# A change to a kernel

A Trainium2 kernel in raw Bass. Each change is traced through the code before it is run; then its result is given, and at the end why.

## The inputs

From the reference program:

~~~python
kernel_name = 'mk_xattn_ffn_d2_seqx_r4_0936c1'
~~~

The reference program's inputs, by name, type and shape:

~~~text
x: float32 [4, 512, 512]
ctx_2048: float32 [4, 1601, 512]
mask_BxS2_ik0: int32 [4, 1601]
L0_xattn_wq: float32 [512, 512]
L0_xattn_bq: float32 [512]
L0_xattn_wkv: float32 [1024, 512]
L0_xattn_bkv: float32 [1024]
L0_xattn_wp: float32 [512, 512]
L0_xattn_bp: float32 [512]
L0_ffn_W1: float32 [2048, 512]
L0_ffn_W2: float32 [512, 2048]
L1_xattn_Wq: float32 [512, 512]
L1_xattn_bq: float32 [512]
L1_xattn_Wk: float32 [512, 512]
L1_xattn_bk: float32 [512]
L1_xattn_Wv: float32 [512, 512]
L1_xattn_bv: float32 [512]
L1_xattn_Wo: float32 [512, 512]
L1_xattn_bo: float32 [512]
L1_xattn_ln_gamma: float32 [512]
L1_xattn_ln_beta: float32 [512]
L1_xattn_residual_scale: float32 []
L1_ffn_W_up: float32 [512, 512]
L1_ffn_W_down: float32 [512, 512]
L1_ffn_W_gate: float32 [8, 512]
L1_ffn_W_expert: float32 [512, 512]
~~~

## The kernel

This version passes the check below. Parts that the changes do not touch are left out, as marked.

~~~python
from contextlib import ExitStack
from itertools import chain
import concourse.bass as bass
from concourse import mybir
F32 = mybir.dt.float32
F32R = mybir.dt.float32r
BF16 = mybir.dt.bfloat16
I32 = mybir.dt.int32
ALU = mybir.AluOpType
ACT = mybir.ActivationFunctionType
AX = mybir.AxisListType
P = 128
B, S, D, T, H, FF, NE = 4, 512, 512, 1601, 16, 2048, 8
DH = D // H
KT = D // P
# ... lines 16 to 19 left out
TT = -(-T // P)
TP = T + T % 2
TROWS = [min(P, T - P * i) for i in range(TT)]
# ... lines 23 to 28 left out
class Banks:
    def __init__(self, slots):
        self.slots, self.at, self.where = slots, -1, {}
        self.free, self.taken, self.turn = {s: None for s in slots}, {s: 0 for s in slots}, 0
    def take(self, key, among=None):
# ... lines 34 to 36 left out
        self.where[key] = self.at
# ... lines 38 to 40 left out
class Chain:
    def __init__(self, sem):
        self.sem, self.n = sem, 0
    def after(self, instruction):
        instruction.then_inc(self.sem, 1)
        self.n += 1
# ... lines 47 to 52 stand in the diff
    return dram[b].rearrange("(r p) d -> p r d", p=P)
class Norm:
    def __init__(self, sbuf, sem, tag):
        self.stats = sbuf(f"stats_{tag}", [P, RT, 6])
        self.mv = sbuf(f"mv_{tag}", [P, RT, 2])
        self.ve = sbuf(f"ve_{tag}", [P, RT])
        self.r = sbuf(f"r_{tag}", [P, RT])
        self.t = sbuf(f"t_{tag}", [P, RT])
        self.var_ready, self.root_ready = sem(f"var_ready_{tag}"), sem(f"root_ready_{tag}")
def build(nc, a, out):
    with ExitStack() as stack:
        V, A, M, G, Y = nc.vector, nc.scalar, nc.tensor, nc.gpsimd, nc.sync
        psum = stack.enter_context(nc.psum_tensor("psum", [P, 8, 512], F32))
        bank = lambda i: psum[:, i, :]
        def allocator(scope):
            return lambda name, shape, dt=F32: scope.enter_context(nc.sbuf_tensor(name, shape, dt))
        def same_place(sbuf, first, second):
            with ExitStack() as brief:
                one = allocator(brief)(*first)
            two = sbuf(*second)
            return one, two
# ... lines 74 to 80 left out
        v_rows = [scratch(f"v_rows{n}", (B, TT * P, D)) for n in range(2)]
# ... lines 82 to 90 left out
        def opened(scope):
            mine = []
            def sem(name):
                mine.append(scope.enter_context(nc.semaphore(name)))
                return mine[-1]
# ... lines 96 to 101 left out
        def load(dst, src, sem):
            dst, src = (x.bitcast(F32) if x.dtype == F32R else x for x in (dst, src))
            Y.dma_start(dst, src).then_inc(sem, 16)
        store = load
        def products(dst, terms, start=True, stop=True):
            for n, (lhs, rhs) in enumerate(terms):
                m = M.matmul(dst, lhs, rhs, start=start and n == 0, stop=stop and n == len(terms) - 1)
            return m
        def transposes(dst, rows, k):
            for r in range(RT):
                m = M.transpose(dst[:, r * P:(r + 1) * P], rows[:, r, k * P:(k + 1) * P], ident[:])
            return m
        def row_products(dst, columns):
            for r in range(RT):
                m = M.matmul(dst[:, r * P:(r + 1) * P], columns[:, r:r + 1].to_broadcast([P, P]), ident[:],
                             start=True, stop=True)
            return m
        def norm_on_dve(own, nm, rows, normed, turn, done):
# ... lines 120 to 126 left out
            V.tensor_scalar(nm.ve[:], nm.mv[:, :, 1], EPS, None, ALU.add).then_inc(nm.var_ready, 1)
# ... lines 128 to 134 left out
            s = own.after(V.tensor_scalar(nm.t[:], nm.t[:], -0.5, 1.5, ALU.mult, ALU.add))
# ... lines 136 to 150 left out
        def quantise_on_dve(own, rows, scale, recip, done):
# ... lines 152 to 163 left out
            s = own.after(V.tensor_scalar(rows[:], rows[:], -127.0, MAGIC, ALU.max, ALU.add))
# ... lines 165 to 171 left out
        G.affine_select(out=ident[:], in_=ident[:], compare_op=ALU.not_equal, fill=1.0,
                        base=0, pattern=[[-1, P]], channel_multiplier=1)
# ... lines 174 to 181 stand in the diff
                n = dram.shape[0] // P
                hi = sbuf(f"{name}_hi", [P, n, padded or width], F32R)
                lo = sbuf(f"{name}_lo", [P, n, padded or width], F32R)
                for k in range(n):
                    for c in range(0, width, 512):
                        w = min(512, width - c)
                        self.tiles.append((dram[k * P:(k + 1) * P, c:c + w], hi[:, k, c:c + w], lo[:, k, c:c + w], w))
                return hi, lo
# ... lines 190 to 199 stand in the diff
                i = j % len(self.stage)
                A.wait_ge(self.landed[i], 16 * (j // len(self.stage)) + 16)
# ... lines 202 to 223 stand in the diff
                sem, close = opened(scope)
                TILES = 2 * (NG * len(KCH) + TT)
                WP = 3
                raw = [context[:, k, :] for k in range(KT)]
# ... lines 228 to 234 stand in the diff
                bq = sbuf("q0_bq", [P, KT])
                parts = [sbuf(f"q0_part{j}", [P, S], F32R) for j in range(2)]
# ... lines 237 to 239 left out
                kt_hi = [sbuf(f"kt_hi{i}", [P, TP], F32R) for i in range(2)]
                kt_lo = [sbuf(f"kt_lo{i}", [P, TP], F32R) for i in range(2)]
# ... lines 242 to 268 stand in the diff
                           *(d[NG * c:NG * (c + 1), :, k, :].rearrange("f p c -> p f c") for d in (w1_hi_d, w1_lo_d)))
                          for c in range(FF // D) for k in range(KT)]
                halved += [(a["w2_t"][f * P:(f + 1) * P, :], w2_hi_d[f], w2_lo_d[f]) for f in range(FT)]
                halved += [(a["wq1_t"][k * P:(k + 1) * P, :], wq_hi_d[k], wq_lo_d[k]) for k in range(KT)]
# ... lines 273 to 277 left out
                kv_banks, q_banks = Banks(range(6)), Banks((6, 7))
# ... lines 279 to 293 left out
                def v_index(b, n, t):
                    return (b * 2 + n) * TT + t
# ... lines 296 to 299 left out
                def k_terms(n, g, k, c0, cw):
                    w_hi, w_lo = wk[n]
# ... lines 302 to 307 left out
                def pe_program():
                    def weight_turns():
                        for _ in range(LATE - 1):
# ... lines 311 to 382 left out
                    for b in range(B):
# ... lines 384 to 386 left out
                        for c in range(len(KCH)):
                            slot, free = kv_banks.take(tile_index(b, 0, c), among=kv_slots(b))
                            if free:
                                M.wait_ge(*free)
                            kv_banks.freed_by(evicted, tile_index(b, 0, c) + 1)
# ... lines 392 to 398 stand in the diff
                                             start=k == 0, stop=k == KT - 1)
                                if k == KT - 1:
# ... lines 401 to 407 stand in the diff
                                        continue
                                    i = tile_index(b, n, g * len(KCH) + c)
                                    slot, free = kv_banks.take(i, among=kv_slots(b))
# ... lines 411 to 416 left out
                                    kv_banks.freed_by(evicted, i + 1)
                                    next(side, None)
# ... lines 419 to 425 stand in the diff
                                if free:
                                    M.wait_ge(*free)
                                terms = []
                                for k in range(KT):
                                    terms += three(c_hi[:, k, t * P:t * P + height], c_lo[:, k, t * P:t * P + height],
                                                   w_hi[:, k, :], w_lo[:, k, :])
                                products(bank(slot)[0:height, :], terms).then_inc(tile_done, 1)
                                kv_banks.freed_by(evicted, i + 1)
                                next(side, None)
                                next(more, None)
                        for _ in chain(side, more):
                            pass
                def act_program():
                    def weight_turns():
                        for _ in range(LATE - 1):
                            yield
                        for k in range(KT):
# ... lines 443 to 451 stand in the diff
                            yield
                            A.wait_ge(h_landed, 16 * (n + 1))
                            if n:
                                A.wait_ge(h_stored, 32 * n)
                            A.activation(h_hi[:], h_raw[:], ACT.Copy).then_inc(h_hi_done, 1)
                            for _ in range(JOB_TICKS - 2):
                                yield
# ... lines 459 to 466 left out
                    def q_of(b):
                        for _ in range(query_ticks(b) if b else 24 - 3):
# ... lines 469 to 475 stand in the diff
                            A.wait_ge(wp_stored, 32)
                        A.activation(step_row[:], bank(q_banks.where["step", b]), ACT.Copy).then_inc(stepped, 1)
# ... lines 478 to 480 left out
                        for k in range(KT):
                            A.wait_ge(turned_ps, KT * job(b) + k + 1)
                            A.activation(xq_t[:, k, :], bank(q_banks.where["turn", b, k]),
                                         ACT.Copy).then_inc(turned, 1)
                            yield
                    def projection_weight():
# ... lines 487 to 489 left out
                        for k in range(KT):
                            A.wait_ge(turned_ps, KT * WP + k + 1)
                            A.activation(xq_t[:, k, :], bank(q_banks.where["wp", k]), ACT.Copy).then_inc(turned, 1)
                            yield
# ... lines 494 to 500 stand in the diff
                        if b:
# ... lines 502 to 508 stand in the diff
                                A.activation(c_hi[:, k, c0:end], raw[k][:, c0:end], ACT.Copy).then_inc(ctx_hi_done, 1)
                        if b == 0:
                            A.wait_ge(biases, 16 * 5)
                        for n in range(2):
                            for g in range(NG):
# ... lines 514 to 516 left out
                                for c, (c0, cw) in enumerate(KCH):
                                    i = tile_index(b, n, g * len(KCH) + c)
                                    A.wait_ge(tile_done, i + 1)
                                    A.activation(kt_hi[s][:, c0:c0 + cw], bank(kv_banks.where[i])[:, 0:cw],
                                                 ACT.Identity, bias=bk[n][:, g:g + 1]).then_inc(k_hi_done, 1)
                                    if n or g:
                                        next(more, None)
                                        next(side, None)
                                        next(beside, None)
                            for t in range(TT):
                                next(side, None)
                                next(beside, None)
                        for _ in side:
                            pass
                    for _ in beside:
                        pass
                def dve_program():
                    def weight_turns():
                        V.wait_ge(rows_landed, 16)
# ... lines 536 to 544 stand in the diff
                            yield
                            V.wait_ge(h_hi_done, n + 1)
                            V.tensor_tensor(h_lo[:], h_raw[:], f32(h_hi[:]), ALU.subtract).then_inc(h_lo_done, 1)
                            for _ in range(JOB_TICKS - 2):
                                yield
                    def q_of(b):
# ... lines 551 to 561 left out
                        for g in range(NG):
# ... lines 563 to 566 left out
                            V.scalar_tensor_tensor(out=full[:], in0=bank(q_banks.where["q", b, g]),
                                                   scalar=w_step[:, g:g + 1], in1=step_row[:],
# ... lines 569 to 572 left out
                            s = own.after(V.tensor_scalar(parts[0][:], full[:], bq[:, g:g + 1], None, ALU.add))
                            V.wait_ge(own.sem, s)
                            V.scalar_tensor_tensor(out=parts[1][:], in0=full[:], scalar=bq[:, g:g + 1],
                                                   in1=f32(parts[0][:]), op0=ALU.add,
# ... lines 577 to 591 left out
                                yield
                    V.tensor_reduce(pick[96:128, :], ident[96:128, 96:104].rearrange("p (j two) -> p j two", two=2),
# ... lines 594 to 600 stand in the diff
                        if b:
# ... lines 602 to 608 stand in the diff
                                V.tensor_tensor(c_lo[:, k, c0:end], raw[k][:, c0:end], f32(c_hi[:, k, c0:end]),
                                                ALU.subtract).then_inc(ctx_lo_done, 1)
                        if b == 0:
                            V.wait_ge(biases, 16 * 5)
                        for n in range(2):
                            for g in range(NG):
# ... lines 615 to 617 left out
                                for c, (c0, cw) in enumerate(KCH):
                                    i = tile_index(b, n, g * len(KCH) + c)
                                    V.wait_ge(k_hi_done, k_index(b, n, g, c) + 1)
                                    V.scalar_tensor_tensor(
                                        out=kt_lo[s][:, c0:c0 + cw], in0=bank(kv_banks.where[i])[:, 0:cw],
                                        scalar=bk[n][:, g:g + 1], in1=f32(kt_hi[s][:, c0:c0 + cw]),
                                        op0=ALU.add, op1=ALU.subtract).then_inc(evicted, 1)
                                    if n or g:
                                        next(side, None)
# ... lines 627 to 640 stand in the diff
                                next(more, None)
                        for _ in chain(side, more):
                            pass
# ... lines 644 to 670 stand in the diff
                                yield
                        Y.wait_ge(turned_ps, KT * max(job(b), 1))
# ... lines 673 to 675 left out
                        for g in range(NG):
                            u = b * NG + g
                            Y.wait_ge(q_split, u + 1)
                            store(q_hi[0][u], parts[0][:], q_stored)
                            store(q_lo[0][u], parts[1][:], q_stored)
# ... lines 681 to 685 left out
                        if b == WP - 2:
# ... lines 687 to 689 left out
                            store(wp_t_d, xq_t[:], wp_stored)
                            Y.wait_ge(w_row_done, 1)
                            store(wp_row_d, step_row[:], wp_stored)
                    def load_keys(u, landed):
                        for quarter in range(3):
                            part = slice(quarter * DH, (quarter + 1) * DH)
                            load(next_k[u][part, :, :], (k_hi, k_lo, k_hi)[quarter][0][u].rearrange("(j d) t -> d j t", d=DH),
# ... lines 697 to 699 left out
                    def load_queries(u, landed):
                        for quarter in range(3):
                            part = slice(quarter * DH, (quarter + 1) * DH)
                            load(next_q[u][part, :, :], (q_hi, q_hi, q_lo)[quarter][0][u].rearrange("(j d) t -> d j t", d=DH),
                                 landed)
                    def next_units():
# ... lines 706 to 714 left out
                            yield
                        Y.wait_ge(tile_done, tile_index(B - 1, 1, 0))
# ... lines 717 to 732 stand in the diff
                        next(side, None)
                        for n in range(2):
                            for g in range(NG):
                                u, s = k_turn(b, n, g), k_turn(b, n, g) % 2
                                for _ in range(len(KCH) - 1):
                                    next(side, None)
                                    next(more, None)
                                    if n or g:
                                        next(beside, None)
                                Y.wait_ge(k_hi_done, k_index(b, n, g, 3) + 1)
                                store(k_hi[n][b * NG + g], kt_hi[s][:], k_stored[s])
                                Y.wait_ge(evicted, tile_index(b, n, g * len(KCH) + 3) + 1)
                                store(k_lo[n][b * NG + g], kt_lo[s][:], k_stored[s])
# ... lines 746 to 748 left out
                                next(side, None)
                                next(more, None)
                                if n or g:
                                    next(beside, None)
# ... lines 753 to 759 stand in the diff
                        for _ in chain(side, more):
                            pass
                    for _ in beside:
# ... lines 763 to 770 stand in the diff
                    Y.wait_ge(unit_1_landed, 16 * 6)
# ... lines 772 to 777 left out
        def attention_0(next_k, next_q, win_max):
            NQ, NSLOT, NPROBS, LAG, CLOSE_AT, TURN_AT, WINDOWS = 3, 3, 8, 2, 4, 11, 3
            LAST_SUM = 1
            with ExitStack() as scope:
# ... lines 782 to 785 left out
                v_st = [sbuf(f"v_st0{s}", [P, TT, P]) for s in range(2)]
# ... lines 787 to 807 left out
                def tile(u, t):
                    return u * TT + t
# ... lines 810 to 828 left out
                def steps():
                    for i in range(UNITS * TT + LAG):
                        u, t = divmod(i, TT)
                        vu, vt = divmod(i - LAG, TT)
                        yield (u, t) if u < UNITS else None, (vu, vt) if vu >= 0 else None
                def pe_program():
# ... lines 835 to 856 left out
                    def closing(u):
# ... lines 858 to 860 left out
                        for w, src in enumerate((acc_sb, den_sb)):
                            for r in range(RT):
                                m = M.transpose(window(slot)[:, w, r * P:(r + 1) * P], src[:, r * P:(r + 1) * P],
# ... lines 864 to 878 left out
                    def values(u, t):
# ... lines 880 to 885 left out
                        for j in range(HPG):
                            m = M.matmul(acc[j * DH:(j + 1) * DH, :], v_st[u % 2][0:rows, t, j * DH:(j + 1) * DH],
                                         pr[0:rows, j, :], start=(t == 0), stop=(t == TT - 1))
# ... lines 889 to 891 left out
                        if t == TT - 1:
# ... lines 893 to 935 left out
                def act_program():
                    def exps(u, t):
                        rows, i = TROWS[t], tile(u, t)
                        if i >= NPROBS:
                            A.wait_ge(tile_read, i - NPROBS + 1)
                            pu, pt = divmod(i - NPROBS, TT)
                            if pt < pooled_tiles(pu):
                                A.wait_ge(pool_added, pool_reads(pu, pt))
                        for j in range(HPG):
                            A.wait_ge(scored, score(u, t, j) + 1)
                            A.activation(probs[i % NPROBS][0:rows, j, :],
                                         bank(score_banks.where["score", u, t, j])[0:rows, :], ACT.Exp,
# ... lines 948 to 956 left out
                    for now, behind in steps():
                        if now:
                            exps(*now)
                        if behind and behind[1] == TT - 1:
# ... lines 961 to 964 left out
                def dve_program():
                    def max_of(u, i):
                        j, r, c = window_of(i)
                        V.wait_ge(max_ps, max_window(u, i) + 1)
                        V.tensor_reduce(win_max[:, r, j, c:c + 1], window(windows.where["max", u, i])[:, :, 0:MV],
                                        AX.XY, ALU.max).then_inc(max_done, 1)
                    def turn(u):
# ... lines 972 to 979 left out
                        V.tensor_reduce(max_cols[:, :, 97:104:2], max_pair[:], AX.X, ALU.add,
                                        negate=True).then_inc(columns, 1)
                    def spread(u):
                        V.wait_ge(turned_ps, u + 1)
                        for j in range(0, HPG, 2):
                            V.tensor_copy(q_st[u % NSLOT][96:128, j:j + 2, :],
                                          window(windows.where["turn", u])[96:128, 0:1, :].to_broadcast([DH, 2, S])
# ... lines 987 to 1016 left out
                def pool_program():
                    for u in range(UNITS):
                        for k in range(1, pooled_tiles(u)):
                            G.wait_ge(exp_done, score(u, k, HPG))
                            if k == 1:
                                if u >= 2:
                                    G.wait_ge(summed, u - 1)
                                before = probs[tile(u, 0) % NPROBS]
                            else:
                                G.wait_ge(pool_added, adds(u) + k - 1)
                                before = pooled[u % 2]
                            G.tensor_tensor(pooled[u % 2][:], before[:], probs[tile(u, k) % NPROBS][:],
                                            ALU.add).then_inc(pool_added, 1)
# ... lines 1030 to 1068 left out
        def ffn_0_and_q_projection_1(early_k, x_hi, x_lo, v_view, mask_i, bound):
            with ExitStack() as scope:
# ... lines 1071 to 1114 left out
                def pe_program():
# ... lines 1116 to 1201 left out
                    for b in range(B):
                        sides = [projected(b + 1) if b + 1 < B else iter(()), queries(b - 1) if b else iter(())]
# ... lines 1204 to 1219 left out
                def act_program():
                    def projected(b):
                        for _ in range(8):
                            yield
                        for k in range(KT):
# ... lines 1225 to 1227 left out
                            A.activation(oq_t[:, k, :], bank(hidden.where["q", b, k]), ACT.Copy).then_inc(q_turned, 1)
# ... lines 1229 to 1267 left out
                    for b in range(B):
                        sides = [projected(b + 1) if b + 1 < B else iter(()), queries(b - 1) if b else iter(())]
# ... lines 1270 to 1284 left out
                def dve_program():
                    def projected(b):
# ... lines 1287 to 1292 left out
                        for r in range(RT):
# ... lines 1294 to 1307 left out
                            V.tensor_tensor(now[:, r, :], now[:, r, :], y[r % 2][:], ALU.add).then_inc(y_done, 1)
# ... lines 1309 to 1358 left out
                    for b in range(B):
                        sides = [projected(b + 1) if b + 1 < B else iter(()), queries(b - 1) if b else iter(())]
# ... lines 1361 to 1373 left out
                        for r in range(RT):
                            V.wait_ge(summed, b * RT + r + 1)
                            V.tensor_tensor(rows[b % 2][:, r, :], bank(4 + r), rows[b % 2][:, r, :],
                                            ALU.add).then_inc(added, 1)
# ... lines 1378 to 1387 left out
                def sp_program():
# ... lines 1389 to 1436 left out
                    for quarter in range(4):
                        part = slice(quarter * DH, (quarter + 1) * DH)
# ... lines 1439 to 1462 left out
        def attention_1(early_k, early_q, early_v, bound):
            n, NQ = 1, 4
            POOLED = [0, 1, 3, 5, 7, 9, 11]
            FIRST_SUM, LAG, W, NPROBS, CLOSE = 2, 2, 2, 5, 8
            HALVES = HPG // W
            with ExitStack() as scope:
# ... lines 1469 to 1591 left out
                def act_program():
                    def exps(u, t, half):
                        rows, i = TROWS[t], tile(u, t)
                        dst = probs[i % NPROBS][0:rows, half * W:half * W + W, :]
                        A.wait_ge(clipped, score(u, t, half) + 1)
                        A.activation(dst, dst, ACT.Exp, scale=1.0 / ROOT).then_inc(exp_done, 1)
# ... lines 1598 to 1609 left out
                def dve_program():
                    def closing(u):
# ... lines 1612 to 1620 left out
                        V.scalar_tensor_tensor(out=rec[:], in0=unity[:], scalar=2.0 - 1e-8, in1=rec[:],
                                               op0=ALU.add, op1=ALU.mult).then_inc(inverted, 1)
# ... lines 1623 to 1653 left out
                def pool_program():
                    for u in range(UNITS):
                        for k in range(1, len(POOLED)):
# ... lines 1657 to 1659 left out
                            if k == 1:
                                if u:
                                    G.wait_ge(summed, u)
                                before = probs[tile(u, POOLED[0]) % NPROBS]
                            else:
                                G.wait_ge(pool_added, adds(u) + k - 1)
                                before = pooled
                            G.tensor_tensor(pooled[:], before[:], this[:], ALU.add).then_inc(pool_added, 1)
# ... lines 1668 to 1702 left out
        def out_projection_and_ffn_1():
            with ExitStack() as scope:
# ... lines 1705 to 1713 left out
                h_hi, h_lo = sbuf("f1_h_hi", [P, KT, S], F32R), sbuf("f1_h_lo", [P, KT, S], F32R)
# ... lines 1715 to 1718 left out
                weights = SplitWeights(sem, [residual[:, r, :] for r in range(RT)] +
# ... lines 1720 to 1742 left out
                def pe_program():
# ... lines 1744 to 1775 left out
                    weights.wait_on_pe(NWO)
# ... lines 1777 to 1779 left out
                    weights.wait_on_pe(NW)
                    for b in range(B):
# ... lines 1782 to 1811 left out
                        for r in range(RT):
# ... lines 1813 to 1815 left out
                            products(ps, of_rows(r, h_hi, h_lo, wd_hi, wd_lo)).then_inc(down_ps, 1)
# ... lines 1817 to 1822 left out
                def act_program():
# ... lines 1824 to 1849 left out
                    for b in range(B):
                        if b:
                            A.wait_ge(stored, 16 * b)
                        else:
                            weights.wait_staged(A)
# ... lines 1855 to 1861 left out
                        A.activation(logits_t[:], bank(banks.where["g", b]), ACT.Copy).then_inc(g_copied, 1)
# ... lines 1863 to 1865 left out
                        for f in range(KT):
                            A.wait_ge(up_ps, b * KT + f + 1)
                            A.activation(h_hi[:, f, :], bank(banks.where["up", b, f]), ACT.Relu).then_inc(h_hi_done, 1)
# ... lines 1869 to 1876 left out
                def dve_program():
                    def projected(b):
# ... lines 1879 to 1887 left out
                        for r in range(RT):
                            V.wait_ge(d_ps, b * RT + r + 1)
                            V.tensor_tensor(delta[:, r, :], bank(banks.where["d", b, r]), bo[:],
                                            ALU.add).then_inc(d_read, 1)
# ... lines 1892 to 1898 left out
                        for r in range(RT):
                            s = own.after(V.tensor_tensor(delta[:, r, :], delta[:, r, :], gamma[:], ALU.mult))
                            V.wait_ge(own.sem, s)
                            V.tensor_tensor(rows[:, r, :], rows[:, r, :], delta[:, r, :], ALU.add).then_inc(x_done, 1)
# ... lines 1903 to 1924 left out
                    for b in range(B):
# ... lines 1926 to 1961 left out
                        for r in range(RT):
                            V.wait_ge(ex_ps, b * RT + r + 1)
                            V.scalar_tensor_tensor(out=residual[:, r, :], in0=bank(banks.where["ex", b, r]),
                                                   scalar=weight[:, r:r + 1], in1=residual[:, r, :], op0=ALU.mult,
                                                   op1=ALU.add).then_inc(ex_read, 1)
                            advance(side, 3)
                        for r in range(RT):
# ... lines 1969 to 1971 left out
                            V.tensor_tensor(residual[:, r, :], bank(banks.where["down", b, r]), residual[:, r, :],
                                            ALU.add).then_inc(added, 1)
# ... lines 1974 to 1978 left out
                def pool_program():
                    def projected(b):
                        G.wait_ge(x_landed, 16 * (b + 1))
                        for r in range(RT):
                            G.tensor_tensor(rows[:, r, :], rows[:, r, :], beta[:], ALU.add).then_inc(beta_added, 1)
# ... lines 1984 to 2076 left out
~~~

## The check

Each version is built for the chip and then run in the instruction-level simulator with its race detector on. The run must end, and the outputs must be finite and agree with the reference within bounds. A version can fail by a data race, a semaphore race, a deadlock, NaN or inf, wrong values, a read of memory that it has not written, or a refusal by the build. The simulator fills memory that was never written with NaN and refuses most reads of bytes that still belong to an earlier tile.

## Change 1, to the kernel above

~~~diff
--- before.py
+++ after.py
@@ -47,6 +47,10 @@
         return self.n
 def f32(ap):
     return ap.bitcast(F32)
+def together(*sides):
+    while sides:
+        sides = [side for side in sides if next(side, sides) is None]
+        yield
 def three(l_hi, l_lo, r_hi, r_lo):
     return [(l_hi, r_hi), (l_hi, r_lo), (l_lo, r_hi)]
 def rows_of(dram, b):
@@ -174,8 +178,8 @@
         V.memset(minus_half[:], -0.5)
         nc.all_engine_barrier()
         class SplitWeights:
-            def __init__(self, sem, stage, tag):
-                self.stage, self.tiles = stage, []
+            def __init__(self, sem, stage, tag, pool=True):
+                self.stage, self.tiles, self.turns = stage, [], 2 if pool else 1
                 self.landed = [sem(f"{tag}_landed{i}") for i in range(len(stage))]
                 self.hi_done, self.lo_dve, self.lo_pool = sem(f"{tag}_hi"), sem(f"{tag}_lo_dve"), sem(f"{tag}_lo_pool")
             def add(self, sbuf, name, dram, width, padded=None):
@@ -190,10 +194,10 @@
             def on_sp(self, j):
                 src, _, _, w = self.tiles[j]
                 i, before = j % len(self.stage), j - len(self.stage)
-                if before >= 0 and before % 2:
+                if before >= 0 and before % self.turns:
                     Y.wait_ge(self.lo_pool, before // 2 + 1)
                 elif before >= 0:
-                    Y.wait_ge(self.lo_dve, before // 2 + 1)
+                    Y.wait_ge(self.lo_dve, before // self.turns + 1)
                 load(self.stage[i][:, 0:w], src, self.landed[i])
             def on_act(self, j):
                 _, hi, _, w = self.tiles[j]
@@ -202,22 +206,24 @@
                 A.activation(hi, self.stage[i][:, 0:w], ACT.Copy).then_inc(self.hi_done, 1)
             def on_dve(self, j):
                 _, hi, lo, w = self.tiles[j]
-                if j % 2 == 0:
+                if j % self.turns == 0:
                     V.wait_ge(self.hi_done, j + 1)
                     V.tensor_tensor(lo, self.stage[j % len(self.stage)][:, 0:w], f32(hi),
                                     ALU.subtract).then_inc(self.lo_dve, 1)
             def on_pool(self, j):
                 _, hi, lo, w = self.tiles[j]
-                if j % 2:
+                if j % self.turns:
                     G.wait_ge(self.hi_done, j + 1)
                     G.tensor_tensor(lo, self.stage[j % len(self.stage)][:, 0:w], f32(hi),
                                     ALU.subtract).then_inc(self.lo_pool, 1)
+            def wait_count(self, engine, count):
+                engine.wait_ge(self.lo_dve, -(-count // self.turns))
+                if self.turns == 2 and count > 1:
+                    engine.wait_ge(self.lo_pool, count // 2)
             def wait_staged(self, engine):
-                engine.wait_ge(self.lo_dve, (len(self.tiles) + 1) // 2)
-                engine.wait_ge(self.lo_pool, len(self.tiles) // 2)
+                self.wait_count(engine, len(self.tiles))
             def wait_on_pe(self, count):
-                M.wait_ge(self.lo_dve, (count + 1) // 2)
-                M.wait_ge(self.lo_pool, count // 2)
+                self.wait_count(M, count)
         def kv_and_q_projection(context, rows, next_k, next_q, win_max):
             with ExitStack() as scope:
                 sbuf = allocator(scope)
@@ -228,7 +234,8 @@
                 spare = next_k[1][:].rearrange("p j t -> p (j t)")
                 spare = [spare[:, i * KT * D:(i + 1) * KT * D].rearrange("p (k c) -> p k c", c=D) for i in range(3)]
                 layer_0 = {"wk0_hi": spare[0], "wk0_lo": spare[1], "wv0_hi": spare[2], "wv0_lo": next_q[1][:]}
-                v_out = [sbuf(f"v_out{i}", [P, D]) for i in range(4)]
+                NV = 3
+                v_out = [sbuf(f"v_out{i}", [P, D]) for i in range(NV)]
                 full, step_row = sbuf("q0_full", [P, S]), sbuf("q0_step_row", [P, S])
                 step, recip = sbuf("q0_step", [P, RT]), sbuf("q0_recip", [P, RT])
                 xq_t = sbuf("q0_xq_t", [P, KT, S], BF16)
@@ -242,27 +249,26 @@
                 bk = [sbuf(f"bk{n}", [P, KT]) for n in range(2)]
                 bv = [sbuf(f"bv{n}", [P, D]) for n in range(2)]
                 nm = Norm(sbuf, sem, "q0")
-                weights = SplitWeights(sem, v_out + [full, step_row], "wa")
+                h_raw, h_hi, h_lo = sbuf("h_raw", [P, D]), sbuf("h_hi", [P, D], F32R), sbuf("h_lo", [P, D], F32R)
+                weights = [SplitWeights(sem, v_out + [h_raw], "wa"), SplitWeights(sem, [full, step_row], "wb", pool=False)]
                 wk, wv = [], []
                 for n, (kd, vd) in enumerate(((a["wkv0_t"][:, 0:D], a["wkv0_t"][:, D:2 * D]), (a["wk1_t"], a["wv1_t"]))):
                     place = sbuf if n else lambda name, shape, dt: layer_0[name]
-                    wk.append(weights.add(place, f"wk{n}", kd, D))
-                    wv.append(weights.add(place, f"wv{n}", vd, D))
+                    wk.append(weights[n].add(place, f"wk{n}", kd, D))
+                    wv.append(weights[n].add(place, f"wv{n}", vd, D))
                 own = Chain(sem("dve_own"))
                 biases, padded = sem("biases"), sem("padded")
                 ctx_landed = [sem(f"ctx_landed{k}") for k in range(KT)]
                 ctx_hi_done, ctx_lo_done = sem("ctx_hi_done"), sem("ctx_lo_done")
                 tile_done, k_hi_done, evicted = sem("tile_done"), sem("k_hi_done"), sem("evicted")
                 k_stored = [sem(f"k_stored{i}") for i in range(2)]
-                v_stored = [sem(f"v_stored{i}") for i in range(4)]
+                v_stored = [sem(f"v_stored{i}") for i in range(NV)]
                 rows_landed, normed, coded = sem("rows_landed"), sem("normed"), sem("coded")
                 stepped_ps, stepped = sem("stepped_ps"), sem("stepped")
                 turned_ps, turned = sem("turned_ps"), sem("turned")
                 w_row_ps, w_row_done, wp_stored = sem("w_row_ps"), sem("w_row_done"), sem("wp_stored")
                 p_step, p_recip = sbuf("wp0_scale", [P, KT]), sbuf("wp0_recip", [P, KT])
-                FIRST_JOB, JOB_TICKS, LATE = 12, 4, 10
-                h_hi = sbuf("h_hi", [P, D], F32R)
-                h_raw, h_lo = same_place(sbuf, ("h_raw", [P, D]), ("h_lo", [P, D], F32R))
+                FIRST_JOB, JOB_TICKS, LATE = 18, 4, 10
                 h_landed, h_hi_done, h_lo_done, h_stored = sem("h_landed"), sem("h_hi_done"), sem("h_lo_done"), sem("h_stored")
                 four = lambda ap: ap.rearrange("p (f c) -> p f c", c=P)
                 halved = [(a["w1_t"][k * P:(k + 1) * P, c * D:(c + 1) * D],
@@ -392,7 +398,7 @@
                             first.append(slot)
                         for k in range(KT):
                             if b == 0:
-                                weights.wait_on_pe(k + 1)
+                                weights[0].wait_on_pe(k + 1)
                             for c, (c0, cw) in enumerate(KCH):
                                 M.wait_ge(ctx_lo_done, split_index(b, k, c) + 1)
                                 m = products(bank(first[c])[:, 0:cw], k_terms(0, 0, k, c0, cw),
@@ -401,7 +407,7 @@
                                     m.then_inc(tile_done, 1)
                         for n in range(2):
                             if b == 0:
-                                weights.wait_on_pe((2 * n + 1) * KT)
+                                weights[n].wait_on_pe(KT)
                             for g in range(NG):
                                 for c, (c0, cw) in enumerate(KCH):
                                     if n == g == 0:
@@ -419,7 +425,7 @@
                                     next(more, None)
                             w_hi, w_lo = wv[n]
                             if b == 0:
-                                weights.wait_on_pe((2 * n + 2) * KT)
+                                weights[n].wait_on_pe(2 * KT)
                             for t, height in enumerate(TROWS):
                                 i = tile_index(b, n, NG * len(KCH) + t)
                                 slot, free = kv_banks.take(i, among=kv_slots(b))
@@ -443,9 +449,20 @@
                             A.wait_ge(turned_ps, k + 1)
                             A.activation(wt[:, k, :], bank(q_banks.where["wq", k]), ACT.Copy).then_inc(turned, 1)
                             yield
+                    def values_weight():
+                        for j in range(KT, 2 * KT):
+                            yield
+                            yield
+                            weights[0].on_act(j)
+                    def weights_1():
+                        for _ in range(8):
+                            yield
+                        for j in range(2 * KT):
+                            yield
+                            yield
+                            weights[1].on_act(j)
                     def halves():
-                        for j in range(KT, len(weights.tiles)):
-                            weights.on_act(j)
+                        for _ in range(FIRST_JOB):
                             yield
                         for n in range(len(halved)):
                             yield
@@ -469,7 +486,7 @@
                             yield
                         A.wait_ge(stepped_ps, b + 1)
                         if b == 0:
-                            weights.wait_staged(A)
+                            weights[1].wait_staged(A)
                         if b:
                             A.wait_ge(q_scaled, b * NG)
                         if b == WP - 1:
@@ -494,7 +511,7 @@
                         A.wait_ge(q_scaled, (WP - 1) * NG)
                         A.wait_ge(w_row_ps, 1)
                         A.activation(step_row[:], bank(q_banks.where["w_row"]), ACT.Copy).then_inc(w_row_done, 1)
-                    beside = halves()
+                    beside = together(values_weight(), weights_1(), halves())
                     for b in range(B):
                         side = side_work(b, weight_turns, q_of, projection_weight)
                         more = picks() if b == B - 1 else iter(())
@@ -502,7 +519,7 @@
                             A.wait_ge(tile_done, b * TILES)
                         for k in range(KT):
                             if b == 0:
-                                weights.on_act(k)
+                                weights[0].on_act(k)
                             A.wait_ge(ctx_landed[k], 16 * b + 16)
                             for c0, cw in KCH:
                                 end = min(c0 + cw, T)
@@ -536,9 +553,20 @@
                         yield from quantise_on_dve(own, rows, w_step, w_recip, coded)
                         for _ in range(LATE - 5):
                             yield
+                    def values_weight():
+                        for j in range(KT, 2 * KT):
+                            yield
+                            yield
+                            weights[0].on_dve(j)
+                    def weights_1():
+                        for _ in range(8):
+                            yield
+                        for j in range(2 * KT):
+                            yield
+                            yield
+                            weights[1].on_dve(j)
                     def halves():
-                        for j in range(KT, len(weights.tiles)):
-                            weights.on_dve(j)
+                        for _ in range(FIRST_JOB):
                             yield
                         for n in range(len(halved)):
                             yield
@@ -594,7 +622,7 @@
                                     AX.X, ALU.add).then_inc(picked, 1)
                     V.memset(f32(c_hi[:, :, T:TP]), 0.0).then_inc(padded, 1)
                     V.memset(f32(c_lo[:, :, T:TP]), 0.0).then_inc(padded, 1)
-                    beside = halves()
+                    beside = together(values_weight(), weights_1(), halves())
                     for b in range(B):
                         side = side_work(b, weight_turns, q_of, projection_weight)
                         more = maxima() if b == B - 1 else iter(())
@@ -602,7 +630,7 @@
                             V.wait_ge(tile_done, b * TILES)
                         for k in range(KT):
                             if b == 0:
-                                weights.on_dve(k)
+                                weights[0].on_dve(k)
                             for c, (c0, cw) in enumerate(KCH):
                                 end = min(c0 + cw, T)
                                 V.wait_ge(ctx_hi_done, split_index(b, k, c) + 1)
@@ -627,14 +655,14 @@
                                         next(beside, None)
                                         next(more, None)
                             if b == n == 0:
-                                weights.wait_staged(V)
+                                weights[0].wait_staged(V)
                             for t, height in enumerate(TROWS):
                                 i = tile_index(b, n, NG * len(KCH) + t)
                                 v = v_index(b, n, t)
                                 V.wait_ge(tile_done, i + 1)
-                                if v >= 4:
-                                    V.wait_ge(v_stored[v % 4], 16 * (v // 4))
-                                V.tensor_tensor(v_out[v % 4][0:height, :], bank(kv_banks.where[i])[0:height, :],
+                                if v >= NV:
+                                    V.wait_ge(v_stored[v % NV], 16 * (v // NV))
+                                V.tensor_tensor(v_out[v % NV][0:height, :], bank(kv_banks.where[i])[0:height, :],
                                                 bv[n][0:height, :], ALU.add).then_inc(evicted, 1)
                                 next(side, None)
                                 next(beside, None)
@@ -644,27 +672,33 @@
                     for _ in beside:
                         pass
                 def pool_program():
-                    for j in range(len(weights.tiles)):
-                        weights.on_pool(j)
+                    for j in range(2 * KT):
+                        weights[0].on_pool(j)
                     for b in range(B):
                         root_on_pool(nm, b)
                 def sp_program():
+                    def weights_1():
+                        for _ in range(4):
+                            yield
+                        for j in range(2 * KT):
+                            if j == 2:
+                                for _ in range(7):
+                                    yield
+                            if j >= 2:
+                                yield
+                                yield
+                            weights[1].on_sp(j)
                     def halves():
-                        for j in range(len(weights.stage), len(weights.tiles)):
-                            weights.on_sp(j)
-                            yield
-                        for _ in range(FIRST_JOB - len(weights.tiles) + len(weights.stage)):
-                            yield
-                        for n, (src, hi, lo) in enumerate(halved):
-                            if n:
-                                Y.wait_ge(h_stored, 32 * n)
+                        for _ in range(FIRST_JOB):
+                            yield
+                        weights[0].wait_staged(Y)
+                        for n, (src, _, _) in enumerate(halved):
                             load(h_raw[:], src, h_landed)
-                            for _ in range(JOB_TICKS - 1):
+                            for _ in range(JOB_TICKS if n else JOB_TICKS - 1):
                                 yield
                             Y.wait_ge(h_lo_done, n + 1)
-                            for dst, part in ((hi, h_hi), (lo, h_lo)):
+                            for dst, part in zip(halved[n][1:], (h_hi, h_lo)):
                                 store(dst, four(part[:]) if len(dst.shape) == 3 else part[:], h_stored)
-                            yield
                     def q_of(b):
                         if b == 0:
                             for _ in range(LATE + 6):
@@ -717,16 +751,16 @@
                         yield from load_keys(1, unit_1_landed)
                         load_queries(1, unit_1_landed)
                     for k in range(KT):
-                        weights.on_sp(k)
+                        weights[0].on_sp(k)
                         load(raw[k][:], a["ctx_t"][0][k * P:(k + 1) * P, :], ctx_landed[k])
                     load(bq[:], a["bq0"], biases)
                     for n in range(2):
                         load(bk[n][:], a[f"bk{n}"], biases)
                         load(bv[n][:], a[f"bv{n}"].partition_broadcast(P), biases)
                     load(rows[:], a["wq0"].rearrange("(r p) d -> p r d", p=P), rows_landed)
-                    for j in range(KT, len(weights.stage)):
-                        weights.on_sp(j)
-                    beside = halves()
+                    for j in range(KT, 2 * KT):
+                        weights[0].on_sp(j)
+                    beside = together(weights_1(), halves())
                     for b in range(B):
                         side = q_of(b)
                         more = next_units() if b == B - 1 else iter(())
@@ -753,7 +787,7 @@
                             for t, height in enumerate(TROWS):
                                 v = v_index(b, n, t)
                                 Y.wait_ge(evicted, tile_index(b, n, NG * len(KCH) + t) + 1)
-                                store(v_rows[n][b][t * P:t * P + height, :], v_out[v % 4][0:height, :], v_stored[v % 4])
+                                store(v_rows[n][b][t * P:t * P + height, :], v_out[v % NV][0:height, :], v_stored[v % NV])
                                 next(side, None)
                                 next(more, None)
                                 next(beside, None)
@@ -763,8 +797,8 @@
                         pass
                     for s in range(2):
                         Y.wait_ge(k_stored[s], 32 * B * NG)
-                    for s in range(4):
-                        Y.wait_ge(v_stored[s], 16 * (B * 2 * TT // 4))
+                    for s in range(NV):
+                        Y.wait_ge(v_stored[s], 16 * len(range(s, B * 2 * TT, NV)))
                     Y.wait_ge(q_stored, 32 * UNITS)
                     Y.wait_ge(wp_stored, 32)
                     Y.wait_ge(h_stored, 32 * len(halved))
~~~

### Trace

1. The hunks, in order.
- `together` steps several generators per tick.
- `SplitWeights` gains `turns` (2 with Pool, 1 without), which changes `on_sp`, `on_dve`, `on_pool` and the waits (`lo_dve`, `lo_pool`).
- `v_out` and `v_stored` shrink from 4 to `NV = 3`.
- Two splitters: `weights[0]` stages in `v_out + [h_raw]`; `weights[1]` stages in `[full, step_row]`, DVE only.
- `h_raw` leaves the bytes of `h_lo`; `FIRST_JOB` goes from 12 to 18.
- PE waits become per layer.
- ACT and DVE get `values_weight`, `weights_1` and a delayed `halves`; SP gets `weights_1` and a new `halves` without the `h_stored` wait.
- Pool runs 8 tiles; the final `v_stored` counts change.

2. `together`. `next(side, sides) is None` is true for a bare yield; an exhausted generator returns the non-None `sides` and is dropped. An empty list ends the loop after one spare yield. Sound.

3. Counts in `SplitWeights`. D=512 gives one tile per k, so each splitter has 8 tiles. For turns=2, `wait_count(4)` waits `lo_dve>=2`, `lo_pool>=2`; count 1 waits `lo_dve>=1` only; count 8 waits 4 and 4. For turns=1, `j % 1 == 0` always, so DVE does every tile and count 8 waits `lo_dve>=8`. In `on_sp`, `before % 1` is 0, so j=2 waits `lo_dve>=1` and j=7 waits 6: the reader of the same stage slot. The later phase keeps the default `pool=True` and its old numbers.

4. Space. One [P, 512] fp32 `v_out` goes (2048 bytes per partition) and `h_raw` takes 2048 of its own. Net zero. Semaphores: landed 6 to 4+2, three more for "wb", one `v_stored` less: +2 net.

5. First tiles of `weights[0]`. SP issues tiles 0..3, each followed by a `ctx_landed` load, before any blocking wait. Then tile 4 waits `lo_dve>=1`, 5 `lo_pool>=1`, 6 `lo_dve>=2`, 7 `lo_pool>=2`. ACT and DVE do tiles 0..3 in their own k loops, whose loads are already issued, and Pool follows `hi_done`. No cycle.

6. Tiles 4..7, in beside ticks. With NG=4, four KCH chunks and TT=13, layer 0 has 12 ticks in the g>=1 groups and 13 in the values loop. `values_weight` yields twice per tile, so ACT does tiles 4,5,6,7 at ticks 3,5,7,9; DVE does 4 and 6 at 3 and 7. All are issued before the value tiles, where PE waits `weights[0].wait_on_pe(8)`. DVE's `weights[0].wait_staged(V)` then waits 4 and 4, which includes Pool's tile 7. Can `v_out` be overwritten while still staged? Each lo follows its hi, so 4 and 4 cover every ACT, DVE and Pool read. Closed.

7. `weights[1]` ticks. SP issues j=0,1 at tick 5; seven yields land on ticks 5..11, two more on 12 and 13, so j=2 is at 14, then 16, ... 24 (10+2j). ACT and DVE do j at 11+2j: 11, 13, ... 25. SP's j=2 at tick 14 needs DVE's j=0 at tick 11; j=7 at 24 needs DVE's j=5 at 21. ACT's j=7 at 25 needs SP's 24.

8. Can this lock against the three-slot `v_out`? DVE's value tile t comes before its tick 13+t and from t=3 needs SP's store of t-3, which comes before SP tick 10+t. The SP loads passed by then, at ticks up to 9+t, need DVE ticks up to 6+t, already done. SP's store t needs only the eviction of t. ACT runs its value ticks without tile waits and blocks only on `landed`, while DVE's eviction of value tile t needs ACT only at ticks up to 12+t. No cycle. DVE's tick 25 is the last of layer 0, and PE's layer-1 waits (`lo_dve>=4`, then 8) are served by ticks 17 and 25.

9. Does SP's side work stall this? Its `q_of(0)` yields 16 times and then waits on `turned_ps`, near beside tick 12 since SP's side ticks lead by five. The loads at tick 5 are already out, and the wq turns use PE and ACT ticks about 10..13, which need ACT's j=0,1 at most. It proceeds.

10. `full` and `step_row`. ACT waits `weights[1].wait_staged(A)`, `lo_dve>=8`, before writing `step_row`. When is it reached? `weight_turns` takes 13 ACT ticks and `q_of(0)` 21 more, so about tick 34 if `side_work` chains them; its lines are left out. Run side by side it would be tick 22, ahead of ACT's own tiles at 23 and 25, a deadlock. DVE's padding `for _ in range(LATE - 5)` at the end of its `weight_turns`, and SP's load only after 16 ticks, suit a chain. `full` is written by a multiply with `step_row` as `in1`, so behind ACT's copy, which follows all 8 lo reads.

11. `halves`. SP's tick 19 runs `weights[0].wait_staged(Y)`, so tile 7's read of `h_raw` is over, and loads job 0. Its yields fall on 19, 20, 21; tick 22 waits `h_lo_done>=1`, stores, and loads job 1. Job n loads at 18+4n for n>=1 and stores at 22+4n. ACT and DVE yield 18 times, then two, work, two: work at 21+4n. Each load precedes its work, each store follows it.

12. Is the removed `h_stored` wait missed? It protected `h_lo` when `h_raw` shared its bytes. Now a load overwrites only `h_raw`, whose readers finished by `h_lo_done>=n+1` (DVE's lo follows `h_hi_done`). The stores read `h_hi` and `h_lo`; ACT waits `h_stored>=32*n` before rewriting `h_hi`, and DVE waits `h_hi_done>=n+1` before rewriting `h_lo`. At most two stores count at once and the wait takes the whole 32, as the Trainium skill's page on DMA demands of a completion semaphore. No race.

13. `NV=3` ends. v runs 0..103: slots get 35, 35 and 34 stores, matching `len(range(s, 104, 3))`. v=3 waits 16 on slot 0; v=103 waits 16*34 on slot 1. Rewrites always follow the full count, one store in flight per semaphore.

14. Pool finishes on_pool(7) after ACT's tick 9 and then serves `root_on_pool`, earlier than before. PE's layer-1 operands are written by ACT and DVE under `lo_dve`.

15. Forecast. No printed line yields a fault. The riskiest new access is the reload of `h_raw` while stores are outstanding, closed by the separate allocation and `Y.wait_ge(h_lo_done, n + 1)`. The remaining doubt is the unprinted `side_work` order behind `weights[1].wait_staged(A)`, which would show as a deadlock. A pass is expected.

Verdict before the run: it passes the check (chance of passing: 85 in 100).

### Result

The version passed the check. It also gave the right result on a Trainium2 chip.

## Why change 1 passed

A near version deadlocked:

~~~text
DeadlockException: Deadlock detected!
simulate(): machine quiescent with 43 timeline(s) still parked — deadlock:
  core 0 I-3666: parked on SemWait { wait: SyncWait { sync_type: semaphore, id: 142, ant_name: Some("h_landed"), wait_mode: sem_ge_imm, wait_value: Some(128), wait_reg: None }, receive_overhead_ns: 4 }
  core 0 I-4349: parked on SemWait { wait: SyncWait { sync_type: semaphore, id: 149, ant_name: Some("q_stored"), wait_mode: sem_ge_imm, wait_value: Some(64), wait_reg: None }, receive_overhead_ns: 11 }
[cut]
~~~

From that version to this one:

~~~diff
--- before.py
+++ after.py
@@ -695,11 +695,9 @@
                         for n, (src, _, _) in enumerate(halved):
                             load(h_raw[:], src, h_landed)
-                            for _ in range(JOB_TICKS - 1):
+                            for _ in range(JOB_TICKS if n else JOB_TICKS - 1):
                                 yield
                             Y.wait_ge(h_lo_done, n + 1)
                             for dst, part in zip(halved[n][1:], (h_hi, h_lo)):
                                 store(dst, four(part[:]) if len(dst.shape) == 3 else part[:], h_stored)
-                            if n == 0:
-                                yield
                     def q_of(b):
                         if b == 0:
~~~

SP's `halves` must keep the pace of ACT and DVE, because each waits for the other through their own queues. ACT and DVE do job n at beside tick 21+4n. Here `for _ in range(JOB_TICKS if n else JOB_TICKS - 1):` puts SP's load of job n at 18+4n (19 for n=0) and its `Y.wait_ge(h_lo_done, n + 1)` at 22+4n, one tick after DVE's subtract.

The near version yields only `JOB_TICKS - 1` times per job, plus one yield for n=0. From n=1 on, its wait for job n falls at 23+3n: tick 29 for n=2, equal to DVE's, then 32 against 33 for n=3, and 41 against 45 for n=6. SP thus blocks on work DVE does later, and the SP stores DVE needs first stay unissued.

The message fits. `h_landed` at 128 is 16*(7+1), so ACT is parked on job 7, whose load follows SP's wait for `h_lo_done` 7. The wait on `q_stored` for 64 is likely DVE, before its tick 45, needing stores behind SP's block; SP's own wait is not printed. The rule comes from the code: an in-order queue must not wait for work that itself needs something behind that wait, and matching tick counts per job keep to this. A lead of a few ticks alone did no harm, since the near version got past its waits for jobs 3 to 5.

The trace in hindsight. The forecast was right. Step 11 decided it: its ticks 18+4n, 21+4n and 22+4n recount correctly, and SP's 18+4n and 22+4n are exactly what the near version loses, though it does not name a deadlock, and step 15 ranks the `h_raw` reload as riskiest instead.

Step 8 is false in "blocks only on `landed`": in those value ticks ACT's `halves` also waits on `h_landed` at ticks 21 and 25 and on `h_stored` at 25, and its `weight_turns`, if it starts with the first side tick, still executes `A.wait_ge(turned_ps, k + 1)` at tick 13. The conclusion stands, because SP and DVE serve the `h_landed` and `h_stored` waits at earlier ticks, PE's transposes serve `turned_ps`, and the version passed.

Step 10 rests on the left-out `side_work`, and "about tick 34" assumes a chain. The pass settles that no deadlock follows from `weights[1].wait_staged(A)`.

To carry over. When one side generator of a kernel with several in-order queues is rescheduled, recount its yields per job against the partner queues for a late job as well as the first, since a period one tick short can drift into a circular wait.
